# A change to a kernel

A Trainium2 kernel in raw Bass. Each change is traced through the code before it is run; then its result is given, and at the end why.

## The inputs

The reference program's inputs, by name, type and shape:

~~~text
x: float32 [128, 128, 2048]
cond_128: float32 [128, 128]
fside_S_0: float32 [128]
L0_cond_W0: float32 [128, 128]
L0_cond_b0: float32 [128]
L0_cond_W1: float32 [128, 128]
L0_cond_b1: float32 [128]
L0_cond_W2: float32 [128, 8]
L0_cond_b2: float32 [8]
L0_cond_weight: float32 [8, 128, 128, 1]
L0_cond_bias_k: float32 [8, 128]
L1_cond_weight: float32 [128, 32, 9]
L1_cond_c_weight: float32 [128, 128]
L2_cond_W0: float32 [128, 128]
L2_cond_b0: float32 [128]
L2_cond_W1: float32 [128, 128]
L2_cond_b1: float32 [128]
L2_cond_W2: float32 [128, 8]
L2_cond_b2: float32 [8]
L2_cond_weight: float32 [8, 128, 128, 1]
L2_cond_bias_k: float32 [8, 128]
L3_cond_weight: float32 [128, 32, 9]
L3_cond_c_weight: float32 [128, 128]
~~~

## The kernel

This version passes the check below. Parts that the changes do not touch are left out, as marked.

~~~python
import concourse.bass as bass
from concourse import mybir
from contextlib import ExitStack
def build_cond_resid(nc, x, small, mix_w, mix_b, conv_w, consts, scratch, out):
    fp32 = mybir.dt.float32
    f32r = mybir.dt.float32r
    ALU = mybir.AluOpType
    ACT = mybir.ActivationFunctionType
    AX_X = mybir.AxisListType.X
    B, C, T = x.shape
    PH = 4
    G = 4
    CG = C // G
    N = T // PH
    OFF = 3
    K = mix_b.shape[0]
    NL = 4
    HALO = N + 2
    SHIFTS = OFF * PH
    HIGH, LOW = 0, 1
    MIXES, CONVS = (0, 2), (1, 3)
    FIRST = 5 * 128 + 4 + 4 * K
    COLUMN, WIDTH = (0, 1, G + 1, G + 2), (1, G, 1, G)
    ctx = ExitStack()
    with ctx:
        def sb(name, shape, dt=fp32):
            return ctx.enter_context(nc.sbuf_tensor(name, shape, dt))
        def sem(name):
            return ctx.enter_context(nc.semaphore(name))
        x_t = sb("x_t", [128, G, N])
        xp = sb("xp", [128, 2, G, N], f32r)
        y1 = sb("y1", [128, 2, PH, HALO], f32r)
        y2 = sb("y2", [128, 2, G, N], f32r)
# ... lines 34 to 37 left out
        mix_sb = {l: sb(f"mix_sb{l}", [128, C, K + 1]) for l in MIXES}
        prod = {l: sb(f"prod{l}", [128, C, K + 1]) for l in MIXES}
        m_sum = {l: sb(f"m_sum{l}", [128, C]) for l in MIXES}
        m_own = {l: sb(f"m_own{l}", [128, 2, C], f32r) for l in MIXES}
        m_parts = {l: sb(f"m_parts{l}", [128, G, 2, C], f32r) for l in MIXES}
        bias = [sb(f"bias{l}", [128, WIDTH[l]]) for l in range(NL)]
        conv_raw = {l: sb(f"conv_raw{l}", [128, SHIFTS * 128]) for l in CONVS}
        conv_parts = {l: sb(f"conv_parts{l}", [128, 2, SHIFTS, 128], f32r) for l in CONVS}
        bias_table = sb("bias_table", [128, B, sum(WIDTH)])
        att_table = sb("att_table", [128, B, len(MIXES), K + 1])
        ps = ctx.enter_context(nc.psum_tensor("ps", [128, 8, N], fp32))
        consts_sb = sb("consts_sb", [128, 160])
        ident = consts_sb[:, 0:128]
        ident_g = consts_sb[:, 128:160]
        def flat(tile, pattern):
            return tile[:].rearrange(f"lane {pattern} -> lane ({pattern})")
        room = sb("room", [128, small.shape[1]])
# ... lines 55 to 65 left out
        emb_sb = part_of([128, B])
        mlp_w_sb = part_of([128, 4, 128])
        mlp_b_sb = part_of([128, 4])
        w2_sb = part_of([128, 2, K])
        b2_sb = part_of([128, 2, K])
        assert taken[0] == FIRST
        ctx_w_sb = part_of([128, 2, G, 128])
        side_sb = part_of([128, G])
        assert taken[0] == small.shape[1]
        mix_b_sb = sb("mix_b_sb", [K, 2, 128])
        hidden0 = sb("hidden0", [128, 2, B])
        hidden1 = sb("hidden1", [128, 2, B])
        att_sb = sb("att_sb", [128, 2, K])
        att_t = sb("att_t", [K, 2, B])
# ... lines 80 to 83 left out
        first_in, ctx_in, mix_b_in = sem("first_in"), sem("ctx_in"), sem("mix_b_in")
        mix_in = {l: sem(f"mix_in{l}") for l in MIXES}
        conv_in = {l: sem(f"conv_in{l}") for l in CONVS}
        hid0_mm, ctx_mm, hid1_mm = sem("hid0_mm"), sem("ctx_mm"), sem("hid1_mm")
        logit_mm, att_mm, att_t_mm, mix_b_mm = sem("logit_mm"), sem("att_mm"), sem("att_t_mm"), sem("mix_b_mm")
        hid0_set, hid1_set, expo_set = sem("hid0_set"), sem("hid1_set"), sem("expo_set")
        conv_high_set, mix_b_read = sem("conv_high_set"), sem("mix_b_read")
        table_act, table_dve = sem("table_act"), sem("table_dve")
        dve_chain = sem("dve_chain")
        logits_set, ctx_read, att_set = sem("logits_set"), sem("ctx_read"), sem("att_set")
        att_t_set = sem("att_t_set")
        conv_ident_set, conv_set = sem("conv_ident_set"), sem("conv_set")
        scaled = {l: sem(f"scaled{l}") for l in MIXES}
        summed = {l: sem(f"summed{l}") for l in MIXES}
        own_high = {l: sem(f"own_high{l}") for l in MIXES}
        own_set = {l: sem(f"own_set{l}") for l in MIXES}
        stored = {l: sem(f"stored{l}") for l in MIXES}
        spare_set, ones_set, zeros_set = sem("spare_set"), sem("ones_set"), sem("zeros_set")
        x_in = sem("x_in")
        m_in = {l: sem(f"m_in{l}") for l in (0, 2)}
        shuffled = [sem(f"shuffled{p}") for p in range(PH)]
        out_done = sem("out_done")
        mm = [sem(f"mm{l}") for l in range(NL)]
        x_high_set, x_low_set = sem("x_high_set"), sem("x_low_set")
# ... lines 108 to 113 left out
        def steps(step):
            for i in range(-1, 3):
                step(i, False)
# ... lines 117 to 119 left out
        def has(i, inner, lag):
            return inner or 0 <= i - lag < B
        def nth(j, k):
            return 4 * j + k + 1
        def is_last(i):
            return i - 2 == B - 1
        def by_phase(q):
            return ps[:, q, :].rearrange("c (m p) -> c p m", p=PH)
        def last_out(g, p):
            return flat(x_t, "g n")[CG * g:CG * (g + 1), :].rearrange("c (n p) -> c p n", p=PH)[:, p, :]
        def segment(part, q):
            return y1[:, part, :, 1 + q * (N // PH):1 + (q + 1) * (N // PH)]
        block = ctx.enter_context(nc.Block())
        @block.sync
        def _(sp):
            def load_x(j):
                for q in range(G):
                    sp.dma_start(x_t[CG * q:CG * (q + 1)],
                                 x[j].rearrange("(g c) (q n) -> q c g n", g=G, q=G)[q]).then_inc(x_in, 16)
            def store_matrix(layer, j):
                sp.wait_ge(own_set[layer], j + 1)
                sp.dma_start(scratch[layer // 2][bass.ds(j, 1)].rearrange("s c w o -> (s c) (w o)"),
                             flat(m_own[layer], "w o").bitcast(fp32)).then_inc(stored[layer], 16)
            def load_matrix(layer, j, first):
                if not first and layer == 0:
                    sp.wait_ge(mm[layer], 4 * j)
                sp.wait_ge(stored[layer], 16 * (j + 1))
                if not first and layer == 2:
                    sp.wait_ge(mm[layer], 4 * j)
                for q in range(G):
                    sp.dma_start(m_parts[layer][CG * q:CG * (q + 1)].rearrange("c g w o -> c g (w o)").bitcast(fp32),
                                 scratch[layer // 2][bass.ds(j, 1)].rearrange("s (g c) w o -> (s c) g (w o)", g=G)).then_inc(m_in[layer], 16)
            sp.dma_start(room[:, 0:FIRST], small[:, 0:FIRST]).then_inc(first_in, 16)
            sp.dma_start(consts_sb[:], consts).then_inc(first_in, 16)
            load_x(0)
            sp.dma_start(conv_raw[1][:], conv_w[0]).then_inc(conv_in[1], 16)
            sp.dma_start(mix_sb[0][:], mix_w[0]).then_inc(mix_in[0], 16)
            sp.dma_start(mix_b_sb[:], mix_b).then_inc(mix_b_in, 16)
            sp.dma_start(room[:, FIRST:], small[:, FIRST:]).then_inc(ctx_in, 16)
            sp.dma_start(mix_sb[2][:], mix_w[1]).then_inc(mix_in[2], 16)
            sp.dma_start(conv_raw[3][:], conv_w[1]).then_inc(conv_in[3], 16)
            store_matrix(0, 0)
            def step(i, inner):
                if has(i, inner, 1) and (inner or i > 1):
                    load_matrix(2, i - 1, False)
                if has(i, inner, -1):
                    load_matrix(0, i + 1, not inner and i == -1)
                if has(i, inner, 3):
                    sp.wait_ge(in_time_set, 4 * (i - 2))
                    sp.dma_start(out[i - 3], o_t[:]).then_inc(out_done, 16)
                if not inner and i == -1:
                    sp.wait_ge(x_low_set, 4)
                    load_x(1)
                if not inner and i == 0:
                    store_matrix(2, 0)
                    load_matrix(2, 0, True)
                if has(i, inner, -2):
                    store_matrix(0, i + 2)
                if has(i, inner, 2) and (inner or not is_last(i)):
                    for g in range(G // 2):
                        sp.wait_ge(phases_set, nth(i - 2, g))
                        for p in range(PH):
                            sp.dma_start(o_ch[CG * g:CG * (g + 1), p, :], o_ph[CG * p:CG * (p + 1), g, :]).then_inc(shuffled[p], 16)
                if has(i, inner, 0) and (inner or i != 0):
                    store_matrix(2, i)
                if has(i, inner, -2) and (inner or i != -1):
                    sp.wait_ge(x_low_set, 4 * (i + 2))
                    load_x(i + 2)
                if not inner and is_last(i):
                    for g in range(G):
                        sp.wait_ge(out_act, 2 * (g + 1))
                        sp.wait_ge(out_dve, 2 * (g + 1))
                        sp.dma_start(out[i - 2][CG * g:CG * (g + 1)],
                                     flat(x_t, "g n")[CG * g:CG * (g + 1)]).then_inc(out_done, 16)
            steps(step)
            with sp.Fori(3, B - 2) as i:
                step(i, True)
            last_steps(step)
            sp.wait_ge(out_done, 16 * (B - 1 + G))
        @block.tensor
        def _(pe):
            pe.wait_ge(first_in, 32)
            for l in range(2):
                nc.tensor.matmul(ps[:, l, 0:B], mlp_w_sb[:, 2 * l, :], emb_sb, start=True, stop=True).then_inc(hid0_mm, 1)
            for l in range(2):
                pe.wait_ge(hid0_set, l + 1)
                nc.tensor.matmul(ps[:, 2 + l, 0:B], mlp_w_sb[:, 2 * l + 1, :], hidden0[:, l, :], start=True, stop=True).then_inc(hid1_mm, 1)
            for l in range(2):
                pe.wait_ge(hid1_set, l + 1)
                nc.tensor.matmul(ps[:, 4 + l, 0:K], hidden1[:, l, :], w2_sb[:, l, :], start=True, stop=True).then_inc(logit_mm, 1)
            for l in range(2):
                pe.wait_ge(att_set, l + 1)
                for k in range(K):
                    last = nc.tensor.matmul(ps[:, 6 - 2 * l + k // 4, k % 4 * B:(k % 4 + 1) * B],
                                            att_sb[:, l, k:k + 1].broadcast_to([128, 128]), ident, start=True, stop=True)
                    if k % 4 == 3:
                        last.then_inc(att_mm, 1)
            for l in range(2):
                nc.tensor.matmul(ps[0:K, l, 0:B], att_sb[:, l, :], ident, start=True, stop=True).then_inc(att_t_mm, 1)
            def keep_busy(bank, times):
                for _ in range(times):
                    nc.tensor.matmul(ps[:, bank, :], xp[:, HIGH, 0, 0:128], xp[:, HIGH, 0, :], start=True, stop=True)
            pe.wait_ge(mix_b_in, 16)
            for l in range(2):
                pe.wait_ge(att_t_set, l + 1)
                nc.tensor.matmul(ps[:, 2 + l, 0:B], mix_b_sb[:, l, :], att_t[:, l, :], start=True, stop=True).then_inc(mix_b_mm, 1)
            pe.wait_ge(ctx_in, 16)
            pe.wait_ge(table_act, 1)
            pe.wait_ge(table_dve, 1)
            for l in range(2):
                for g in range(G):
                    last = nc.tensor.matmul(ps[:, 6 + l, g * B:(g + 1) * B], ctx_w_sb[:, l, g, :], emb_sb, start=True, stop=True)
                last.then_inc(ctx_mm, 1)
            pe.wait_ge(x_high_set, 1)
            keep_busy(0, 10)
            pe.wait_ge(mix_b_read, 2)
            PASSES = ((HIGH, HIGH), (HIGH, LOW), (LOW, HIGH))
            MIX, CONV = G * len(PASSES), SHIFTS * len(PASSES)
            ROUNDS = 2 * (MIX + CONV)
            LAG = 3
            def mix(layer, j, t, k, src, wait_src, wait_bank):
                rows = slice(CG * t, CG * (t + 1))
                g, n = divmod(k, len(PASSES))
                m, a = PASSES[n]
                if t == 0 and k == 0:
                    pe.wait_ge(m_in[layer], 16 * G * (j + 1))
                if t == 0 and n == 0:
                    pe.wait_ge(wait_src, nth(j, g))
                if k == 0:
                    wait_bank(t)
                ins = nc.tensor.matmul(ps[:, t, :], m_parts[layer][rows, g, m, :], src[rows, a, g, :],
                                       start=(k == 0), stop=(k == MIX - 1))
                if k == MIX - 1:
                    ins.then_inc(mm[layer], 1)
            def conv(layer, j, t, k, src, wait_src, wait_bank):
                rows = slice(CG * t, CG * (t + 1))
                s, n = divmod(k, len(PASSES))
                p_in, q = divmod(s, OFF)
                w, a = PASSES[n]
                if t == 0 and n == 0 and q == 0:
                    wait_src(p_in)
                if k == 0:
                    wait_bank(t)
                ins = nc.tensor.matmul(ps[:, 4 + t, :], conv_parts[layer][rows, w, PH * q + p_in, :], src[rows, a, p_in, q:q + N],
                                       start=(k == 0), stop=(k == CONV - 1))
                if k == CONV - 1:
                    ins.then_inc(mm[layer], 1)
            def tile_round(i, inner, t, r):
                now, last, before = has(i, inner, 0), has(i, inner, 1), has(i, inner, 2)
                def free0(q):
                    if inner or i >= 2:
                        pe.wait_ge(low_set[2], nth(i - 2, q))
                def free3(g):
                    if last:
                        pe.wait_ge(low_set[1], nth(i - 1, g))
                    elif before:
                        pe.wait_ge(phases_set, nth(i - 3, g))
                def free2(p):
                    if now:
                        pe.wait_ge(low_set[0], nth(i, p))
                    elif last:
                        pe.wait_ge(low_set[2], nth(i - 2, p))
                def free1(g):
                    if before:
                        pe.wait_ge(phases_set, nth(i - 2, g))
                    elif last:
                        pe.wait_ge(low_set[1], nth(i - 1, g))
                def ready3(p):
                    if p == 0 and not inner and i == 2:
                        pe.wait_ge(conv_set, 2)
                    pe.wait_ge(low_set[2], nth(i - 2, p))
                def ready1(p):
                    if p == 0:
                        if not inner and i == 0:
                            pe.wait_ge(zeros_set, 1)
                            pe.wait_ge(conv_set, 1)
                            pe.wait_ge(table_act, 2)
                            pe.wait_ge(table_dve, 2)
                            pe.wait_ge(ctx_read, 2)
                        pe.wait_ge(low_set[0], nth(i, G - 1))
                if r < MIX:
                    if now:
                        mix(0, i, t, r, xp, x_low_set, free0)
                elif r < MIX + CONV:
                    if before:
                        conv(3, i - 2, t, r - MIX, y3, ready3, free3)
                elif r < 2 * MIX + CONV:
                    if last:
                        mix(2, i - 1, t, r - MIX - CONV, y2, low_set[1], free2)
                elif now:
                    conv(1, i, t, r - 2 * MIX - CONV, y1, ready1, free1)
            def step(i, inner):
                if not inner and i == 0:
                    for r in range(MIX):
                        for t in range(G):
                            tile_round(0, False, t, r)
                for r in range(ROUNDS):
                    for t in range(G):
                        own = r - LAG * t
                        if not inner and i == 0 and own < MIX:
                            continue
                        if own >= 0:
                            tile_round(i, inner, t, own)
                        elif inner or i >= 0:
                            tile_round(i - 1, inner, t, own + ROUNDS)
# ... lines 325 to 329 left out
        def _(act):
            act.wait_ge(spare_set, 1)
            nc.scalar.activation(spare[:], spare[:], ACT.Gelu)
            act.wait_ge(first_in, 32)
            for l in range(2):
                act.wait_ge(hid0_mm, l + 1)
                nc.scalar.activation(hidden0[:, l, :], ps[:, l, 0:B], ACT.Gelu, bias=mlp_b_sb[:, 2 * l:2 * l + 1]).then_inc(hid0_set, 1)
            for l in range(2):
                act.wait_ge(hid1_mm, l + 1)
                nc.scalar.activation(hidden1[:, l, :], ps[:, 2 + l, 0:B], ACT.Gelu,
                                     bias=mlp_b_sb[:, 2 * l + 1:2 * l + 2]).then_inc(hid1_set, 1)
            for l in range(2):
                act.wait_ge(logits_set, l + 1)
                nc.scalar.activation(expo[:, l, :], logits[:, l, :], ACT.Exp, bias=neg_max[:, l:l + 1],
                                     accum_out=total[:, l:l + 1]).then_inc(expo_set, 1)
            def conv_high_part(layer):
                act.wait_ge(conv_ident_set, layer // 2 + 1)
                nc.scalar.copy(flat(conv_parts[layer], "w s m")[:, 0:SHIFTS * 128], conv_raw[layer][:]).then_inc(conv_high_set, 1)
            def att_rows(l):
                act.wait_ge(att_mm, 2 * l + 1)
                nc.scalar.copy(att_table[:, :, l, 0:4].rearrange("c j k -> c k j"),
                               ps[:, 6 - 2 * l, :].rearrange("c (k j) -> c k j", k=4)).then_inc(table_act, 1)
            def x_high(j, first):
                act.wait_ge(x_in, 16 * G * (j + 1))
                if not first:
                    act.wait_ge(mm[0], 4 * j)
                for g in range(G):
                    nc.scalar.copy(xp[:, HIGH, g, :], x_t[:, g, :]).then_inc(x_high_set, 1)
            att_rows(0)
            x_high(0, True)
            conv_high_part(1)
            att_rows(1)
            for l in range(2):
                act.wait_ge(mix_b_mm, l + 1)
                nc.scalar.copy(bias_table[:, :, COLUMN[2 * l]], ps[:, 2 + l, 0:B]).then_inc(mix_b_read, 1)
            for l in range(2):
                act.wait_ge(ctx_mm, l + 1)
                for g in range(G):
                    last = nc.scalar.activation(bias_table[:, :, COLUMN[2 * l + 1] + g], ps[:, 6 + l, g * B:(g + 1) * B],
                                                ACT.Identity, bias=side_sb[:, g:g + 1])
                last.then_inc(ctx_read, 1)
            def high(layer, j, k, dst, src, first):
                act.wait_ge(mm[layer], nth(j, k))
                if k == 0:
                    act.wait_ge(bias_set[layer], j + 1)
                    if not first:
                        act.wait_ge(mm[layer + 1], 4 * j)
                nc.scalar.activation(dst, src, ACT.Identity,
                                     bias=bias[layer][:, k % WIDTH[layer]:k % WIDTH[layer] + 1]).then_inc(high_set[layer], 1)
            def step(i, inner):
                now, last, before = has(i, inner, 0), has(i, inner, 1), has(i, inner, 2)
                if last:
                    for g in range(G):
                        high(1, i - 1, g, y2[:, HIGH, g, :], ps[:, 4 + g, :], not inner and i == 1)
                if now:
                    for q in range(G):
                        high(0, i, q, segment(HIGH, q), by_phase(q), not inner and i == 0)
                if now and has(i, inner, -1):
                    x_high(i + 1, False)
                if before:
                    final = not inner and is_last(i)
                    for g in range(G):
                        act.wait_ge(mm[3], nth(i - 2, g))
                        if g == 0:
                            act.wait_ge(bias_set[3], i - 1)
                            if final:
                                act.wait_ge(x_low_set, 4 * B)
                            elif inner or i > 2:
                                for p in range(PH):
                                    act.wait_ge(shuffled[p], 16 * G * (i - 2))
                        if final:
                            for p in range(2):
                                rows = slice(CG * p, CG * (p + 1))
                                nc.scalar.activation(last_out(g, p), ps[rows, 4 + g, :], ACT.Identity,
                                                     bias=bias[3][rows, g:g + 1]).then_inc(out_act, 1)
                        else:
                            nc.scalar.activation(o_ph[:, g, :], ps[:, 4 + g, :], ACT.Identity,
                                                 bias=bias[3][:, g:g + 1]).then_inc(phases_set, 1)
                if not inner and i == 0:
                    conv_high_part(3)
                if last:
                    for p in range(PH):
                        high(2, i - 1, p, y3[:, HIGH, p, 1:N + 1], ps[:, p, :], not inner and i == 1)
                if before and (inner or not is_last(i)):
                    act.wait_ge(phases_set, 4 * (i - 1))
                    if inner or i > 2:
                        act.wait_ge(in_time_set, 4 * (i - 2))
                    for g in range(G // 2, G):
                        for p in range(PH):
                            act.dma_start(o_ch[CG * g:CG * (g + 1), p, :], o_ph[CG * p:CG * (p + 1), g, :]).then_inc(shuffled[p], 16)
            steps(step)
            with act.Fori(3, B - 2) as i:
# ... lines 422 to 424 left out
        def _(dve):
            chained = [0]
            def chain(ins):
                chained[0] += 1
                ins.then_inc(dve_chain, 1)
                dve.wait_ge(dve_chain, chained[0])
            def conv_identity(layer):
                dve.wait_ge(conv_in[layer], 16)
                shifts = conv_raw[layer][:].rearrange("p (s m) -> p s m", s=SHIFTS)
                for p in range(PH):
                    own = shifts[:, PH + p, CG * p:CG * (p + 1)]
                    last = nc.vector.tensor_tensor(own, own, ident_g, ALU.add)
                last.then_inc(conv_ident_set, 1)
            def conv_low_part(layer):
                dve.wait_ge(conv_high_set, layer // 2 + 1)
                parts = flat(conv_parts[layer], "w s m")
                nc.vector.tensor_tensor(parts[:, SHIFTS * 128:], conv_raw[layer][:], parts[:, 0:SHIFTS * 128].bitcast(fp32),
                                        ALU.subtract).then_inc(conv_set, 1)
            def att_rows(l):
                dve.wait_ge(att_mm, 2 * l + 2)
                nc.vector.tensor_copy(att_table[:, :, l, 4:K].rearrange("c j k -> c k j"),
                                      ps[:, 7 - 2 * l, :].rearrange("c (k j) -> c k j", k=4)).then_inc(table_dve, 1)
            def matrix(layer, j, first):
                l = layer // 2
                if first:
                    dve.wait_ge(mix_in[layer], 16)
                    dve.wait_ge(ones_set, 1)
                    dve.wait_ge(table_act, l + 1)
                    dve.wait_ge(table_dve, l + 1)
                if not first:
                    dve.wait_ge(summed[layer], j)
                nc.vector.tensor_tensor(prod[layer][:], mix_sb[layer][:],
                                        att_table[:, bass.ds(j, 1), l, :].broadcast_to([128, C, K + 1]),
                                        ALU.mult).then_inc(scaled[layer], 1)
                dve.wait_ge(scaled[layer], j + 1)
                nc.vector.tensor_reduce(m_sum[layer][:], prod[layer][:], AX_X, ALU.add).then_inc(summed[layer], 1)
                dve.wait_ge(summed[layer], j + 1)
                if not first:
                    dve.wait_ge(stored[layer], 16 * j)
                nc.vector.tensor_copy(m_own[layer][:, HIGH], m_sum[layer][:]).then_inc(own_high[layer], 1)
                dve.wait_ge(own_high[layer], j + 1)
                nc.vector.tensor_tensor(m_own[layer][:, LOW], m_sum[layer][:], m_own[layer][:, HIGH].bitcast(fp32),
                                        ALU.subtract).then_inc(own_set[layer], 1)
            dve.wait_ge(first_in, 32)
            for l in range(2):
                dve.wait_ge(logit_mm, l + 1)
                chain(nc.vector.tensor_tensor(logits[:, l, :], ps[:, 4 + l, 0:K], b2_sb[:, l, :], ALU.add))
                chain(nc.vector.reduce_max(top[:, l:l + 1], logits[:, l, :], AX_X))
                nc.vector.tensor_scalar(neg_max[:, l:l + 1], top[:, l:l + 1], -1.0, None, ALU.mult).then_inc(logits_set, 1)
            for l in range(2):
                dve.wait_ge(expo_set, l + 1)
                chain(nc.vector.reciprocal(inv[:, l:l + 1], total[:, l:l + 1]))
                nc.vector.tensor_scalar(att_sb[:, l, :], expo[:, l, :], inv[:, l:l + 1], None, ALU.mult).then_inc(att_set, 1)
            att_rows(0)
            matrix(0, 0, True)
            for l in range(2):
                dve.wait_ge(att_t_mm, l + 1)
                nc.vector.tensor_copy(att_t[:, l, :], ps[0:K, l, 0:B]).then_inc(att_t_set, 1)
            conv_identity(1)
            att_rows(1)
            matrix(0, 1, False)
            conv_low_part(1)
            def low(layer, j, k, dst, src, high):
                dve.wait_ge(high_set[layer], nth(j, k))
                nc.vector.scalar_tensor_tensor(out=dst, in0=src, scalar=bias[layer][:, k % WIDTH[layer]:k % WIDTH[layer] + 1],
                                               in1=high.bitcast(fp32), op0=ALU.add, op1=ALU.subtract).then_inc(low_set[layer], 1)
            def step(i, inner):
                now, last = has(i, inner, 0), has(i, inner, 1)
                if last:
                    for g in range(G):
                        low(1, i - 1, g, y2[:, LOW, g, :], ps[:, 4 + g, :], y2[:, HIGH, g, :])
                if now:
                    for q in range(G):
                        low(0, i, q, segment(LOW, q), by_phase(q), segment(HIGH, q))
                if not inner and i == 0:
                    matrix(2, 0, True)
                if now and has(i, inner, -2):
                    matrix(0, i + 2, False)
                if now and (inner or i != 0):
                    matrix(2, i, False)
                if not inner and is_last(i):
                    dve.wait_ge(bias_set[3], B)
                    dve.wait_ge(x_low_set, 4 * B)
                    for g in range(G):
                        dve.wait_ge(mm[3], nth(i - 2, g))
                        for p in range(2, PH):
                            rows = slice(CG * p, CG * (p + 1))
                            nc.vector.tensor_scalar(last_out(g, p), ps[rows, 4 + g, :], bias[3][rows, g:g + 1], None,
                                                    ALU.add).then_inc(out_dve, 1)
                if last:
                    for p in range(PH):
                        low(2, i - 1, p, y3[:, LOW, p, 1:N + 1], ps[:, p, :], y3[:, HIGH, p, 1:N + 1])
# ... lines 517 to 520 left out
        @block.gpsimd
        def _(pool):
            nc.gpsimd.memset(spare[:], 0.0).then_inc(spare_set, 1)
            nc.gpsimd.memset(att_table[:, :, :, K:K + 1], 1.0).then_inc(ones_set, 1)
            for beside in (y1, y3):
                last = nc.gpsimd.memset(beside[:, :, :, 0:HALO:HALO - 1].bitcast(fp32), 0.0)
            last.then_inc(zeros_set, 1)
            def conv_identity(layer):
                pool.wait_ge(conv_in[layer], 16)
                shifts = conv_raw[layer][:].rearrange("p (s m) -> p s m", s=SHIFTS)
                for p in range(PH):
                    own = shifts[:, PH + p, CG * p:CG * (p + 1)]
                    last = nc.gpsimd.tensor_tensor(own, own, ident_g, ALU.add)
                last.then_inc(conv_ident_set, 1)
            def conv_low_part(layer):
                pool.wait_ge(conv_high_set, layer // 2 + 1)
                parts = flat(conv_parts[layer], "w s m")
                nc.gpsimd.tensor_tensor(parts[:, SHIFTS * 128:], conv_raw[layer][:], parts[:, 0:SHIFTS * 128].bitcast(fp32),
                                        ALU.subtract).then_inc(conv_set, 1)
            def set_bias(layer, j):
                nc.gpsimd.tensor_copy(bias[layer][:], bias_table[:, bass.ds(j, 1), COLUMN[layer]:COLUMN[layer] + WIDTH[layer]].rearrange("c j g -> c (j g)")).then_inc(bias_set[layer], 1)
            def x_low(j):
                for g in range(G):
                    pool.wait_ge(x_high_set, nth(j, g))
                    nc.gpsimd.tensor_tensor(xp[:, LOW, g, :], x_t[:, g, :], xp[:, HIGH, g, :].bitcast(fp32),
                                            ALU.subtract).then_inc(x_low_set, 1)
            def in_time(j):
                ov = o_t[:].rearrange("c (n p) -> c p n", p=PH)
                for p in range(PH):
                    nc.gpsimd.tensor_copy(ov[:, p, :], o_ch[:, p, :]).then_inc(in_time_set, 1)
            def step(i, inner):
                now, last, before = has(i, inner, 0), has(i, inner, 1), has(i, inner, 2)
                if now and last:
                    pool.wait_ge(low_set[1], 4 * i)
                    set_bias(1, i)
                if now and (inner or i + 1 < B):
                    pool.wait_ge(low_set[0], 4 * (i + 1))
                    set_bias(0, i + 1)
                if now and has(i, inner, -1):
                    x_low(i + 1)
                if not inner and i == 0:
                    conv_low_part(3)
                if before and (inner or i - 1 < B):
                    pool.wait_ge(phases_set, 4 * (i - 1))
                    set_bias(3, i - 1)
                if before and (inner or not is_last(i)):
                    if inner or i > 2:
                        pool.wait_ge(out_done, 16 * (i - 2))
                    for p in range(PH):
                        pool.wait_ge(shuffled[p], 16 * G * (i - 1))
                if last and (inner or i < B):
                    pool.wait_ge(low_set[2], 4 * i)
                    set_bias(2, i)
                if before and (inner or not is_last(i)):
                    in_time(i - 2)
            pool.wait_ge(first_in, 32)
            x_low(0)
            pool.wait_ge(mix_b_read, 2)
            pool.wait_ge(ctx_read, 2)
            for layer in range(NL):
                set_bias(layer, 0)
            conv_identity(3)
            steps(step)
            with pool.Fori(3, B - 2) as i:
                step(i, True)
            last_steps(step)
def kernel(x, cond_128, fside_S_0, **weights):
# ... lines 588 to 593 left out
    B, C, T = x.shape
    K = w["L0_cond_bias_k"].shape[0]
    G, PH, SHIFTS = 4, 4, 12
    CG = C // G
    TAPS = w["L1_cond_weight"].shape[2]
    def by_phases(a):
        a = a.reshape(*a.shape[:-1], G, 1, CG)
        return np.broadcast_to(a, (*a.shape[:-2], PH, CG)).reshape(*a.shape[:-2], PH * CG)
# ... lines 602 to 612 left out
    def mixing(a):
        return np.concatenate([a[..., 0].transpose(2, 1, 0), np.eye(C, dtype=a.dtype)[:, :, None]], axis=2)
# ... lines 615 to 633 left out
    aps = {name: nc.dram_tensor(name, a.shape, mybir.dt.from_np(a.dtype), kind="ExternalInput").ap()
           for name, a in arrays.items()}
    scratch = nc.dram_tensor("mixed", (2, B, C, 2, C), mybir.dt.float32, kind="Internal").ap()
    out = nc.dram_tensor("out", (B, C, T), mybir.dt.float32, kind="ExternalOutput").ap()
# ... lines 638 to 641 left out
~~~

## The check

Each version is built for the chip and then run in the instruction-level simulator with its race detector on. The run must end, and the outputs must be finite and agree with the reference within bounds. A version can fail by a data race, a semaphore race, a deadlock, NaN or inf, wrong values, a read of memory that it has not written, or a refusal by the build. The simulator fills memory that was never written with NaN and refuses most reads of bytes that still belong to an earlier tile. The race detector takes semaphore waits and drains, with what follows from them, as order. Queue order serves between TensorE's matmuls and transposes, except in the row-tile case below; on another engine it does not order a compute instruction's write after an earlier compute instruction's read, whatever the distance. It also counts as data races, when nothing orders them, two engines on one PSUM bank and 32-partition quadrant, reads included; two matmuls from different row tiles of one tiling mode into one bank and quadrant; and two Pool instructions in which different Q7 cores both read or both write the same 16 partitions, the cores being counted from each operand's start partition. A wait on an engine's compute instruction covers its earlier compute instructions. Most reads of SBUF or PSUM bytes last written under another tensor's name are refused, padding included.

## Change 1, to the kernel above

~~~diff
--- before.py
+++ after.py
@@ -45,6 +45,8 @@
         conv_parts = {l: sb(f"conv_parts{l}", [128, 2, SHIFTS, 128], f32r) for l in CONVS}
         bias_table = sb("bias_table", [128, B, sum(WIDTH)])
         att_table = sb("att_table", [128, B, len(MIXES), K + 1])
+        att_first = sb("att_first", [128, len(MIXES), K + 1])
+        spread = sb("spread", [128, 128], f32r)
         ps = ctx.enter_context(nc.psum_tensor("ps", [128, 8, N], fp32))
         consts_sb = sb("consts_sb", [128, 160])
         ident = consts_sb[:, 0:128]
@@ -98,6 +100,10 @@
         own_high = {l: sem(f"own_high{l}") for l in MIXES}
         own_set = {l: sem(f"own_set{l}") for l in MIXES}
         stored = {l: sem(f"stored{l}") for l in MIXES}
+        att_first_mm, att_first_set = sem("att_first_mm"), sem("att_first_set")
+        spread_set, spread_mm = sem("spread_set"), sem("spread_mm")
+        spread_act, spread_dve = sem("spread_act"), sem("spread_dve")
+        filler_set = sem("filler_set")
         spare_set, ones_set, zeros_set = sem("spare_set"), sem("ones_set"), sem("zeros_set")
         x_in = sem("x_in")
         m_in = {l: sem(f"m_in{l}") for l in (0, 2)}
@@ -151,10 +157,10 @@
                                  scratch[layer // 2][bass.ds(j, 1)].rearrange("s (g c) w o -> (s c) g (w o)", g=G)).then_inc(m_in[layer], 16)
             sp.dma_start(room[:, 0:FIRST], small[:, 0:FIRST]).then_inc(first_in, 16)
             sp.dma_start(consts_sb[:], consts).then_inc(first_in, 16)
+            sp.dma_start(mix_b_sb[:], mix_b).then_inc(mix_b_in, 16)
+            sp.dma_start(mix_sb[0][:], mix_w[0]).then_inc(mix_in[0], 16)
             load_x(0)
             sp.dma_start(conv_raw[1][:], conv_w[0]).then_inc(conv_in[1], 16)
-            sp.dma_start(mix_sb[0][:], mix_w[0]).then_inc(mix_in[0], 16)
-            sp.dma_start(mix_b_sb[:], mix_b).then_inc(mix_b_in, 16)
             sp.dma_start(room[:, FIRST:], small[:, FIRST:]).then_inc(ctx_in, 16)
             sp.dma_start(mix_sb[2][:], mix_w[1]).then_inc(mix_in[2], 16)
             sp.dma_start(conv_raw[3][:], conv_w[1]).then_inc(conv_in[3], 16)
@@ -162,8 +168,10 @@
             def step(i, inner):
                 if has(i, inner, 1) and (inner or i > 1):
                     load_matrix(2, i - 1, False)
-                if has(i, inner, -1):
-                    load_matrix(0, i + 1, not inner and i == -1)
+                if not inner and i in (0, 1):
+                    store_matrix(0, i + 1)
+                if has(i, inner, 0) and has(i, inner, -1):
+                    load_matrix(0, i + 1, False)
                 if has(i, inner, 3):
                     sp.wait_ge(in_time_set, 4 * (i - 2))
                     sp.dma_start(out[i - 3], o_t[:]).then_inc(out_done, 16)
@@ -173,7 +181,7 @@
                 if not inner and i == 0:
                     store_matrix(2, 0)
                     load_matrix(2, 0, True)
-                if has(i, inner, -2):
+                if has(i, inner, -2) and (inner or i > 0):
                     store_matrix(0, i + 2)
                 if has(i, inner, 2) and (inner or not is_last(i)):
                     for g in range(G // 2):
@@ -198,51 +206,72 @@
             sp.wait_ge(out_done, 16 * (B - 1 + G))
         @block.tensor
         def _(pe):
-            pe.wait_ge(first_in, 32)
-            for l in range(2):
-                nc.tensor.matmul(ps[:, l, 0:B], mlp_w_sb[:, 2 * l, :], emb_sb, start=True, stop=True).then_inc(hid0_mm, 1)
-            for l in range(2):
-                pe.wait_ge(hid0_set, l + 1)
-                nc.tensor.matmul(ps[:, 2 + l, 0:B], mlp_w_sb[:, 2 * l + 1, :], hidden0[:, l, :], start=True, stop=True).then_inc(hid1_mm, 1)
-            for l in range(2):
-                pe.wait_ge(hid1_set, l + 1)
-                nc.tensor.matmul(ps[:, 4 + l, 0:K], hidden1[:, l, :], w2_sb[:, l, :], start=True, stop=True).then_inc(logit_mm, 1)
-            for l in range(2):
-                pe.wait_ge(att_set, l + 1)
+            def keep_busy(times):
+                for _ in range(times):
+                    nc.tensor.matmul(ps[:, 7, :], y2[:, HIGH, 0, 0:128], y2[:, HIGH, 0, :], start=True, stop=True)
+            def att_to_all(l):
                 for k in range(K):
                     last = nc.tensor.matmul(ps[:, 6 - 2 * l + k // 4, k % 4 * B:(k % 4 + 1) * B],
                                             att_sb[:, l, k:k + 1].broadcast_to([128, 128]), ident, start=True, stop=True)
                     if k % 4 == 3:
                         last.then_inc(att_mm, 1)
+            pe.wait_ge(filler_set, 1)
+            keep_busy(7)
+            pe.wait_ge(first_in, 32)
+            for l in range(2):
+                nc.tensor.matmul(ps[:, l, 0:B], mlp_w_sb[:, 2 * l, :], emb_sb, start=True, stop=True).then_inc(hid0_mm, 1)
+            keep_busy(1)
+            for l in range(2):
+                pe.wait_ge(hid0_set, l + 1)
+                nc.tensor.matmul(ps[:, 2 + l, 0:B], mlp_w_sb[:, 2 * l + 1, :], hidden0[:, l, :], start=True, stop=True).then_inc(hid1_mm, 1)
+            keep_busy(1)
+            for l in range(2):
+                pe.wait_ge(hid1_set, l + 1)
+                nc.tensor.matmul(ps[:, 4 + l, 0:K], hidden1[:, l, :], w2_sb[:, l, :], start=True, stop=True).then_inc(logit_mm, 1)
+            keep_busy(3)
+            for l in range(2):
+                pe.wait_ge(att_set, l + 1)
+                nc.tensor.matmul(ps[:, 2 + l, 0:K], ident[:, 0:1].broadcast_to([128, 128]), att_sb[:, l, :],
+                                 start=True, stop=True).then_inc(att_first_mm, 1)
             for l in range(2):
                 nc.tensor.matmul(ps[0:K, l, 0:B], att_sb[:, l, :], ident, start=True, stop=True).then_inc(att_t_mm, 1)
-            def keep_busy(bank, times):
-                for _ in range(times):
-                    nc.tensor.matmul(ps[:, bank, :], xp[:, HIGH, 0, 0:128], xp[:, HIGH, 0, :], start=True, stop=True)
+            att_to_all(0)
             pe.wait_ge(mix_b_in, 16)
             for l in range(2):
                 pe.wait_ge(att_t_set, l + 1)
-                nc.tensor.matmul(ps[:, 2 + l, 0:B], mix_b_sb[:, l, :], att_t[:, l, :], start=True, stop=True).then_inc(mix_b_mm, 1)
-            pe.wait_ge(ctx_in, 16)
-            pe.wait_ge(table_act, 1)
-            pe.wait_ge(table_dve, 1)
-            for l in range(2):
-                for g in range(G):
-                    last = nc.tensor.matmul(ps[:, 6 + l, g * B:(g + 1) * B], ctx_w_sb[:, l, g, :], emb_sb, start=True, stop=True)
-                last.then_inc(ctx_mm, 1)
-            pe.wait_ge(x_high_set, 1)
-            keep_busy(0, 10)
+                nc.tensor.matmul(ps[:, 2 + l, B:2 * B], mix_b_sb[:, l, :], att_t[:, l, :], start=True, stop=True).then_inc(mix_b_mm, 1)
+            att_to_all(1)
+            pe.wait_ge(spread_set, 1)
+            pe.wait_ge(own_set[0], 1)
+            for g in range(G):
+                rows = slice(CG * g, CG * (g + 1))
+                nc.tensor.matmul(ps[:, g, N // 2:], spread[rows, :], flat(m_own[0], "w o")[rows, :],
+                                 start=True, stop=True).then_inc(spread_mm, 1)
+            def side_bias():
+                pe.wait_ge(ctx_in, 16)
+                pe.wait_ge(table_act, 1)
+                pe.wait_ge(table_dve, 1)
+                for l in range(2):
+                    for g in range(G):
+                        last = nc.tensor.matmul(ps[:, 6 + l, g * B:(g + 1) * B], ctx_w_sb[:, l, g, :], emb_sb, start=True, stop=True)
+                    last.then_inc(ctx_mm, 1)
             pe.wait_ge(mix_b_read, 2)
             PASSES = ((HIGH, HIGH), (HIGH, LOW), (LOW, HIGH))
             MIX, CONV = G * len(PASSES), SHIFTS * len(PASSES)
             ROUNDS = 2 * (MIX + CONV)
             LAG = 3
-            def mix(layer, j, t, k, src, wait_src, wait_bank):
+            def mix(layer, j, t, k, src, wait_src, wait_bank, first=False):
                 rows = slice(CG * t, CG * (t + 1))
                 g, n = divmod(k, len(PASSES))
                 m, a = PASSES[n]
                 if t == 0 and k == 0:
-                    pe.wait_ge(m_in[layer], 16 * G * (j + 1))
+                    if layer == 2:
+                        pe.wait_ge(m_in[layer], 16 * G * (j + 1))
+                    elif first:
+                        pe.wait_ge(spread_act, 1)
+                        pe.wait_ge(spread_dve, 1)
+                    else:
+                        pe.wait_ge(m_in[layer], 16 * G * j)
                 if t == 0 and n == 0:
                     pe.wait_ge(wait_src, nth(j, g))
                 if k == 0:
@@ -284,6 +313,10 @@
                         pe.wait_ge(phases_set, nth(i - 2, g))
                     elif last:
                         pe.wait_ge(low_set[1], nth(i - 1, g))
+                    elif g < 2:
+                        pe.wait_ge(table_act, 2 + g)
+                    else:
+                        pe.wait_ge(ctx_read, g - 1)
                 def ready3(p):
                     if p == 0 and not inner and i == 2:
                         pe.wait_ge(conv_set, 2)
@@ -293,13 +326,10 @@
                         if not inner and i == 0:
                             pe.wait_ge(zeros_set, 1)
                             pe.wait_ge(conv_set, 1)
-                            pe.wait_ge(table_act, 2)
-                            pe.wait_ge(table_dve, 2)
-                            pe.wait_ge(ctx_read, 2)
                         pe.wait_ge(low_set[0], nth(i, G - 1))
                 if r < MIX:
                     if now:
-                        mix(0, i, t, r, xp, x_low_set, free0)
+                        mix(0, i, t, r, xp, x_low_set, free0, not inner and i == 0)
                 elif r < MIX + CONV:
                     if before:
                         conv(3, i - 2, t, r - MIX, y3, ready3, free3)
@@ -313,6 +343,7 @@
                     for r in range(MIX):
                         for t in range(G):
                             tile_round(0, False, t, r)
+                    side_bias()
                 for r in range(ROUNDS):
                     for t in range(G):
                         own = r - LAG * t
@@ -345,29 +376,35 @@
             def conv_high_part(layer):
                 act.wait_ge(conv_ident_set, layer // 2 + 1)
                 nc.scalar.copy(flat(conv_parts[layer], "w s m")[:, 0:SHIFTS * 128], conv_raw[layer][:]).then_inc(conv_high_set, 1)
-            def att_rows(l):
-                act.wait_ge(att_mm, 2 * l + 1)
-                nc.scalar.copy(att_table[:, :, l, 0:4].rearrange("c j k -> c k j"),
-                               ps[:, 6 - 2 * l, :].rearrange("c (k j) -> c k j", k=4)).then_inc(table_act, 1)
+            def att_rows(bank, l, half):
+                act.wait_ge(att_mm, 2 * l + half + 1)
+                nc.scalar.copy(att_table[:, :, l, 4 * half:4 * half + 4].rearrange("c j k -> c k j"),
+                               ps[:, bank, :].rearrange("c (k j) -> c k j", k=4)).then_inc(table_act, 1)
             def x_high(j, first):
                 act.wait_ge(x_in, 16 * G * (j + 1))
                 if not first:
                     act.wait_ge(mm[0], 4 * j)
                 for g in range(G):
                     nc.scalar.copy(xp[:, HIGH, g, :], x_t[:, g, :]).then_inc(x_high_set, 1)
-            att_rows(0)
+            def side_bias():
+                for l in range(2):
+                    act.wait_ge(ctx_mm, l + 1)
+                    for g in range(G):
+                        last = nc.scalar.activation(bias_table[:, :, COLUMN[2 * l + 1] + g], ps[:, 6 + l, g * B:(g + 1) * B],
+                                                    ACT.Identity, bias=side_sb[:, g:g + 1])
+                    last.then_inc(ctx_read, 1)
+            for l in range(2):
+                act.wait_ge(att_t_mm, l + 1)
+                nc.scalar.copy(att_t[:, l, :], ps[0:K, l, 0:B]).then_inc(att_t_set, 1)
+            att_rows(6, 0, 0)
+            for l in range(2):
+                act.wait_ge(mix_b_mm, l + 1)
+                nc.scalar.copy(bias_table[:, :, COLUMN[2 * l]], ps[:, 2 + l, B:2 * B]).then_inc(mix_b_read, 1)
             x_high(0, True)
+            act.wait_ge(spread_mm, 2)
+            nc.scalar.copy(m_parts[0][:, 0:2].rearrange("c g w o -> c g (w o)"), ps[:, 0:2, N // 2:]).then_inc(spread_act, 1)
             conv_high_part(1)
-            att_rows(1)
-            for l in range(2):
-                act.wait_ge(mix_b_mm, l + 1)
-                nc.scalar.copy(bias_table[:, :, COLUMN[2 * l]], ps[:, 2 + l, 0:B]).then_inc(mix_b_read, 1)
-            for l in range(2):
-                act.wait_ge(ctx_mm, l + 1)
-                for g in range(G):
-                    last = nc.scalar.activation(bias_table[:, :, COLUMN[2 * l + 1] + g], ps[:, 6 + l, g * B:(g + 1) * B],
-                                                ACT.Identity, bias=side_sb[:, g:g + 1])
-                last.then_inc(ctx_read, 1)
+            att_rows(4, 1, 0)
             def high(layer, j, k, dst, src, first):
                 act.wait_ge(mm[layer], nth(j, k))
                 if k == 0:
@@ -384,6 +421,9 @@
                 if now:
                     for q in range(G):
                         high(0, i, q, segment(HIGH, q), by_phase(q), not inner and i == 0)
+                if not inner and i == 0:
+                    att_rows(5, 1, 1)
+                    side_bias()
                 if now and has(i, inner, -1):
                     x_high(i + 1, False)
                 if before:
@@ -428,44 +468,45 @@
                 chained[0] += 1
                 ins.then_inc(dve_chain, 1)
                 dve.wait_ge(dve_chain, chained[0])
-            def conv_identity(layer):
-                dve.wait_ge(conv_in[layer], 16)
-                shifts = conv_raw[layer][:].rearrange("p (s m) -> p s m", s=SHIFTS)
-                for p in range(PH):
-                    own = shifts[:, PH + p, CG * p:CG * (p + 1)]
-                    last = nc.vector.tensor_tensor(own, own, ident_g, ALU.add)
-                last.then_inc(conv_ident_set, 1)
             def conv_low_part(layer):
                 dve.wait_ge(conv_high_set, layer // 2 + 1)
                 parts = flat(conv_parts[layer], "w s m")
                 nc.vector.tensor_tensor(parts[:, SHIFTS * 128:], conv_raw[layer][:], parts[:, 0:SHIFTS * 128].bitcast(fp32),
                                         ALU.subtract).then_inc(conv_set, 1)
-            def att_rows(l):
-                dve.wait_ge(att_mm, 2 * l + 2)
-                nc.vector.tensor_copy(att_table[:, :, l, 4:K].rearrange("c j k -> c k j"),
-                                      ps[:, 7 - 2 * l, :].rearrange("c (k j) -> c k j", k=4)).then_inc(table_dve, 1)
-            def matrix(layer, j, first):
+            def att_rows(bank, l, half):
+                dve.wait_ge(att_mm, 2 * l + half + 1)
+                nc.vector.tensor_copy(att_table[:, :, l, 4 * half:4 * half + 4].rearrange("c j k -> c k j"),
+                                      ps[:, bank, :].rearrange("c (k j) -> c k j", k=4)).then_inc(table_dve, 1)
+            def att_of_first(l):
+                dve.wait_ge(att_first_mm, l + 1)
+                nc.vector.tensor_copy(att_first[:, l, 0:K], ps[:, 2 + l, 0:K]).then_inc(att_first_set, 1)
+            def matrix(layer, j, first=False, second=False):
                 l = layer // 2
                 if first:
                     dve.wait_ge(mix_in[layer], 16)
                     dve.wait_ge(ones_set, 1)
-                    dve.wait_ge(table_act, l + 1)
-                    dve.wait_ge(table_dve, l + 1)
-                if not first:
+                    dve.wait_ge(att_first_set, l + 1)
+                    att = att_first[:, l:l + 1, :]
+                else:
                     dve.wait_ge(summed[layer], j)
-                nc.vector.tensor_tensor(prod[layer][:], mix_sb[layer][:],
-                                        att_table[:, bass.ds(j, 1), l, :].broadcast_to([128, C, K + 1]),
+                    att = att_table[:, bass.ds(j, 1), l, :]
+                nc.vector.tensor_tensor(prod[layer][:], mix_sb[layer][:], att.broadcast_to([128, C, K + 1]),
                                         ALU.mult).then_inc(scaled[layer], 1)
                 dve.wait_ge(scaled[layer], j + 1)
                 nc.vector.tensor_reduce(m_sum[layer][:], prod[layer][:], AX_X, ALU.add).then_inc(summed[layer], 1)
                 dve.wait_ge(summed[layer], j + 1)
+                if layer == 0 and second:
+                    dve.wait_ge(spread_mm, G)
                 if not first:
                     dve.wait_ge(stored[layer], 16 * j)
                 nc.vector.tensor_copy(m_own[layer][:, HIGH], m_sum[layer][:]).then_inc(own_high[layer], 1)
                 dve.wait_ge(own_high[layer], j + 1)
                 nc.vector.tensor_tensor(m_own[layer][:, LOW], m_sum[layer][:], m_own[layer][:, HIGH].bitcast(fp32),
                                         ALU.subtract).then_inc(own_set[layer], 1)
+            nc.vector.memset(y2[:, HIGH, 0, :].bitcast(fp32), 0.0).then_inc(filler_set, 1)
             dve.wait_ge(first_in, 32)
+            nc.vector.tensor_copy(spread[:].rearrange("c (t o) -> c t o", t=G),
+                                  ident_g.rearrange("c (t o) -> c t o", t=1).broadcast_to([128, G, CG])).then_inc(spread_set, 1)
             for l in range(2):
                 dve.wait_ge(logit_mm, l + 1)
                 chain(nc.vector.tensor_tensor(logits[:, l, :], ps[:, 4 + l, 0:K], b2_sb[:, l, :], ALU.add))
@@ -475,14 +516,17 @@
                 dve.wait_ge(expo_set, l + 1)
                 chain(nc.vector.reciprocal(inv[:, l:l + 1], total[:, l:l + 1]))
                 nc.vector.tensor_scalar(att_sb[:, l, :], expo[:, l, :], inv[:, l:l + 1], None, ALU.mult).then_inc(att_set, 1)
-            att_rows(0)
-            matrix(0, 0, True)
-            for l in range(2):
-                dve.wait_ge(att_t_mm, l + 1)
-                nc.vector.tensor_copy(att_t[:, l, :], ps[0:K, l, 0:B]).then_inc(att_t_set, 1)
-            conv_identity(1)
-            att_rows(1)
-            matrix(0, 1, False)
+            for l in range(2):
+                att_of_first(l)
+            matrix(0, 0, first=True)
+            for g in range(G):
+                if g == 1:
+                    dve.wait_ge(spread_mm, G)
+                    nc.vector.tensor_copy(m_parts[0][:, 2:4].rearrange("c g w o -> c g (w o)"), ps[:, 2:4, N // 2:]).then_inc(spread_dve, 1)
+                dve.wait_ge(x_high_set, g + 1)
+                nc.vector.tensor_tensor(xp[:, LOW, g, :], x_t[:, g, :], xp[:, HIGH, g, :].bitcast(fp32),
+                                        ALU.subtract).then_inc(x_low_set, 1)
+            att_rows(7, 0, 1)
             conv_low_part(1)
             def low(layer, j, k, dst, src, high):
                 dve.wait_ge(high_set[layer], nth(j, k))
@@ -497,11 +541,17 @@
                     for q in range(G):
                         low(0, i, q, segment(LOW, q), by_phase(q), segment(HIGH, q))
                 if not inner and i == 0:
-                    matrix(2, 0, True)
-                if now and has(i, inner, -2):
-                    matrix(0, i + 2, False)
+                    dve.wait_ge(table_act, 1)
+                    dve.wait_ge(table_dve, 1)
+                    matrix(0, 1, second=True)
+                    matrix(2, 0, first=True)
+                if not inner and i == 1:
+                    matrix(0, 2)
+                    dve.wait_ge(table_act, 3)
+                if now and has(i, inner, -2) and (inner or i != 0):
+                    matrix(0, i + 2)
                 if now and (inner or i != 0):
-                    matrix(2, i, False)
+                    matrix(2, i)
                 if not inner and is_last(i):
                     dve.wait_ge(bias_set[3], B)
                     dve.wait_ge(x_low_set, 4 * B)
@@ -521,6 +571,7 @@
         @block.gpsimd
         def _(pool):
             nc.gpsimd.memset(spare[:], 0.0).then_inc(spare_set, 1)
+            nc.gpsimd.memset(att_first[:, :, K:K + 1], 1.0)
             nc.gpsimd.memset(att_table[:, :, :, K:K + 1], 1.0).then_inc(ones_set, 1)
             for beside in (y1, y3):
                 last = nc.gpsimd.memset(beside[:, :, :, 0:HALO:HALO - 1].bitcast(fp32), 0.0)
@@ -574,12 +625,14 @@
                 if before and (inner or not is_last(i)):
                     in_time(i - 2)
             pool.wait_ge(first_in, 32)
-            x_low(0)
+            conv_identity(1)
             pool.wait_ge(mix_b_read, 2)
-            pool.wait_ge(ctx_read, 2)
-            for layer in range(NL):
+            for layer in MIXES:
                 set_bias(layer, 0)
             conv_identity(3)
+            pool.wait_ge(ctx_read, 2)
+            for layer in CONVS:
+                set_bias(layer, 0)
             steps(step)
             with pool.Fori(3, B - 2) as i:
                 step(i, True)
~~~

### Trace

1. Hunks, in order.
 - Buffers: `att_first`, `spread` (f32r) and seven semaphores are added.
 - SP: `mix_b` and `mix_w[0]` load earlier. The `load_matrix(0, 0)` trip is gone, and `store_matrix(0, 1)` and `(0, 2)` move to steps 0 and 1.
 - PE prologue: fillers go to bank 7. New `att_first` matmuls write banks 2 and 3, `att_t` stays in banks 0 and 1, and `att_to_all` writes 6,7 and then 4,5. The `mix_b` matmuls move to columns B:2B of banks 2,3. Spread matmuls write banks 0-3 from column N//2. `side_bias` goes after the first mix.
 - PE steps: `mix` waits on `spread_act`/`spread_dve` for the first matrix, `free1` gains a first-trip branch, and `ready1` loses three waits.
 - ACT: it now copies `att_t`, three of the four table halves and `m_parts[0][:, 0:2]`. The side bias comes later.
 - DVE: `att_of_first`, the `spread` build, the first `x_low`, `m_parts[0][:, 2:4]`, and matrices 1 and 2 later.
 - Pool: `conv_identity(1)` is added, the first `x_low` leaves, and the biases are set in two groups.

2. Sizes. `att_rows` splits a whole bank of N columns as `(k j)` with k=4, and `ident` is 128 wide, so B=128 and N=512. A bank holds 512 fp32. `att_first` takes [0:K], `mix_b` [128:256], spread [256:512]. The columns are disjoint, but banks 2 and 3 are shared by all three.

3. Is the first matrix right? `spread[c, t, o] = ident_g[c, o]`. If `ident_g` repeats a 32x32 identity, row block g yields `m_own[32g+o]` in every partition 32t+o, which is what the DMA put into `m_parts`. Output is 256 columns (w o), matching `c g (w o)`. The four row tiles g go to four different banks, so no row-tile conflict arises. The values agree.

4. `att_first`: the stationary operand `ident[:, 0:1].broadcast_to([128, 128])` picks row 0 of `att_sb`, which is batch 0, on every partition. Column K is filled by the Pool memset issued before the one that increments `ones_set`. A wait on an engine's compute instruction covers its earlier compute instructions, and `matrix` waits on `ones_set`. Closed.

5. Fillers: `y2[:, HIGH, 0, :]` is written under its own name by the DVE memset, and `pe.wait_ge(filler_set, 1)` precedes them. ACT later overwrites y2 only after `mm[1]`, which covers the fillers. Bank 7 is next written by PE itself, in queue order, by full-height tiles.

6. Does bank 2 have a reader when `mix_b` is written? The earlier occupant is hid1, read by ACT; `pe.wait_ge(hid1_set, l + 1)` closes that one. The new occupant is `att_first`, read on DVE by `nc.vector.tensor_copy(att_first[:, l, 0:K], ps[:, 2 + l, 0:K])`, which increments `att_first_set`. PE must have that read behind it before `nc.tensor.matmul(ps[:, 2 + l, B:2 * B], mix_b_sb...)`.
 - PE's waits between the loop of `att_first` matmuls and the `mix_b` matmul are `mix_b_in >= 16` (a DMA) and `att_t_set >= l + 1`.
 - `att_t_set` is now incremented by ACT, whose copies wait only on `att_t_mm`, that is, on PE. ACT's earlier waits on DVE stop at `logits_set`.
 - PE's last wait on DVE is `att_set >= 2`, reached before `att_of_first(0)`.
 - `att_first_set` is waited on by DVE alone.
 So for l=0 the DVE read of bank 2 columns 0:8 and the PE write of bank 2 columns 128:256 have no order. The same holds for l=1 in bank 3. In the removed code `att_t_set` came from DVE, but bank 2 then had no DVE reader.

7. Do the disjoint columns excuse it? No: the Trainium skill's PSUM page says that two engines on one bank and 32-partition quadrant collide whether or not the bytes differ. The check counts such a pair too. All four quadrants are touched on both sides. `att_to_all(0)` in between is eight matmuls without a wait, so it may supply time but supplies no order.

8. Spread matmuls next. PE waits on `spread_set` and `own_set[0] >= 1`, both from DVE. `own_set` follows `att_of_first`, so the DVE reads are covered here. ACT's reads of `ps[:, 2 + l, B:2 * B]` into `bias_table` increment `mix_b_read`, yet `pe.wait_ge(mix_b_read, 2)` stands after the spread loop. Does `own_set` imply them? `matrix(0, 0)` waits on `mix_in`, `ones_set`, `att_first_set` and its own semaphores, none of which follows `mix_b_read`. So spread g=2 and g=3 write banks 2 and 3 unordered with the ACT reads: a second pair of the same kind. Banks 0 and 1 are safe through `att_t_set >= 2`.

9. Spread readers: ACT reads banks 0,1 after `spread_mm >= 2`, while PE writes 2,3. DVE reads 2,3 after `spread_mm >= G`. The first mix waits for both `spread_act` and `spread_dve`. Closed.

10. `m_own[0]` is rewritten by `matrix(0, 1)`: `spread_mm >= 4` and `stored[0] >= 16` precede the write. `att_table` for matrix 1 follows `table_act >= 1` and `table_dve >= 1`.

11. Banks 4-7 in the first conv: g=0 needs `table_act >= 2` (bank 4 read), g=1 needs 3 (bank 5), and g=2,3 need `ctx_read` 1 and 2. Context matmuls into 6,7 wait on `table_act >= 1` and `table_dve >= 1`. `att_to_all(1)` into 4,5 follows the logit reads through `att_set`. These match.

12. Liveness: SP step 0 waits on `own_set[0] >= 2`; DVE reaches `matrix(0, 1)` after `low(0, 0, ..)`, which needs only the spread path. `load_matrix(0, 1)` then waits on `mm[0] >= 4` and `stored[0] >= 32`, and gives `m_in[0]` 64 = 16·4·1, which `mix` at j=1 expects. DVE at step 1 needs `stored[0] >= 32` and later 48; the store of matrix 2 opens SP's step 1. A middle trip j needs 64·j, also matching. ACT's `side_bias` needs `ctx_mm`, issued before the rest of PE's step 0. No cycle appears.

13. `x_low_set`: DVE makes 1-4, and Pool's fifth follows `x_high_set >= 5`, which ACT reaches after `mm[0] >= 4`, hence after PE's wait for four. `conv_ident_set` now has Pool as its only producer. No semaphore race. The text of `last_steps` and `part_of` is left out and does not bear on the finding.

14. Weighing: the values and the waits for liveness hold. The first fault is in the prologue, between the DVE copy of `att_first` and the PE `mix_b` matmul in bank 2. It is unordered on every schedule, and the ACT/spread pair follows. The forecast is a PSUM bank data race.

Verdict before the run: it fails with a data race (chance of passing: 4 in 100).

### Result

The version failed with a data race.

~~~text
PsumBankConflict: PSUM bank conflict (core 0): PE WRITE(ps) and the earlier DVE READ(ps) both use PSUM bank 2, partitions 0-31, and nothing orders them: the earlier instruction is DVE instruction #13 and engine PE is only synchronized with DVE instructions through #12.
Prior Instruction I-3386 : DVE TensorCopy wait:S[att_first_mm]>=1 out=[dt.float32@att_first_set:[[18, 128], [1, 8]]] in=[dt.float32@ps_set+1024:[[4096, 128], [1, 8]]]  update:S[att_first_set]++1
Current Instruction I-368 :  PE Matmult wait:S[att_t_set]>=1 out=[dt.float32@ps_set+1152:[[4096, 128], [1, 128]]] in=[dt.float32@att_t_set:[[256, 8], [1, 128]], dt.float32@mix_b_sb_set:[[256, 8], [1, 128]]] start_tensor_calc=True stop_tensor_calc=True tile_size=(32, 128) tile_position=(0, 0)  update:S[mix_b_mm]++1
Prior Instruction Traceback:
  File 
~~~

## Trying a fix

Step 6 found this fault: prior DVE #13 is `att_of_first(0)` reading bank 2, while current PE I-368, the `mix_b` matmul, is ordered only through #12, the second `att_set` increment. Step 8's ACT/spread pair in banks 2 and 3 needs the same mending.

~~~diff
--- before.py
+++ after.py
@@ -240,6 +240,8 @@
             for l in range(2):
                 pe.wait_ge(att_t_set, l + 1)
+                pe.wait_ge(att_first_set, l + 1)
                 nc.tensor.matmul(ps[:, 2 + l, B:2 * B], mix_b_sb[:, l, :], att_t[:, l, :], start=True, stop=True).then_inc(mix_b_mm, 1)
             att_to_all(1)
+            pe.wait_ge(mix_b_read, 2)
             pe.wait_ge(spread_set, 1)
             pe.wait_ge(own_set[0], 1)
@@ -256,5 +258,4 @@
                         last = nc.tensor.matmul(ps[:, 6 + l, g * B:(g + 1) * B], ctx_w_sb[:, l, g, :], emb_sb, start=True, stop=True)
                     last.then_inc(ctx_mm, 1)
-            pe.wait_ge(mix_b_read, 2)
             PASSES = ((HIGH, HIGH), (HIGH, LOW), (LOW, HIGH))
             MIX, CONV = G * len(PASSES), SHIFTS * len(PASSES)
~~~

Each `mix_b` matmul now follows the DVE read of its bank, and the spread matmuls follow both ACT reads. The moved wait also orders the `mix_b` row tile at 0 before spread tiles 2 and 3. Both waits count increments whose matmuls PE has already issued, so no cycle is expected. The risk is a fault that the first one hid, in the rearranged steps or the left-out lines. Chance of passing: 86 in 100.

The patched version passed the check.

The run confirms that the patched version passes, on the simulator and not on a chip. It cures the reported fault. It tested both waits together, so it proves the need of the moved `mix_b_read` wait by itself no further than the code does. That wait also holds back the spread matmuls into banks 0 and 1, which ACT's `mix_b` reads do not touch; placed at `g == 2` it would leave them that overlap.

## Why change 1 failed

The rule that decides the case is in the check's text and on the PSUM page of the Trainium skill: two engines on one bank and quadrant conflict, even at disjoint columns. Before the change, bank 2 had no DVE reader ahead of the `mix_b` matmul, and no spread matmul followed it; `hid1_set` covered the ACT read that came earlier.

A chip is exposed as well: if the accesses overlap, the skill page gives `PSUM_COLLISION` and mostly wrong data for the reader, here `att_first`. Whether they overlap in time is not run; nothing in the code excludes it.

The trace in hindsight. Step 6 decided it, and step 7 closed the excuse of disjoint columns.

One clause of step 12 is false: `low(0, 0, ..)` does not need "only the spread path". It waits on `high_set[0]`, whose first ACT instruction also waits on `bias_set[0]`, raised by Pool after `conv_identity(1)` and `mix_b_read`; and DVE passes `conv_low_part(1)` first. Those waits close no cycle, so the step's conclusion stands.

Step 3's "no row-tile conflict arises" holds for the spread matmuls among themselves, which is all that it compares. It leaves out another pair: the `mix_b` matmuls, 8 rows high, run as 32-row tiles at row 0 in banks 2 and 3. Spread tiles 2 and 3 start at rows 64 and 96 in those banks, and in the failing version no wait orders them after the `mix_b` writes. The eight full-height matmuls of `att_to_all(1)` stand between them in the queue, and no message shows whether queue order through those would serve. The moved `mix_b_read` wait does, since ACT's reads follow `mix_b_mm`.

Recounts hold: seven semaphores, three table halves on ACT, `table_act` 2 and 3 for banks 4 and 5, `m_in[0]` at 64 for j=1.

Step 8's pair, spread matmuls against ACT's `mix_b` reads, stands in the code. No message reports it, and the patched version closes it with the same wait. Step 3 made its values conditional on the layout of `ident_g`, which is not printed; the pass supports it.

To carry over. When a PSUM bank gains a reader on another engine, or a semaphore's producer moves from one engine to another, list for the next access to that bank every other engine that has read or written it in the same 32-partition quadrant, whatever the columns, and find the wait that covers each, directly or through other waits.
